# A change to a kernel

A Trainium2 kernel in raw Bass. Each change is traced through the code before it is run; then its result is given, and at the end why.

## The inputs

The reference program's inputs, by name, type and shape:

~~~text
L0_attn_hidden_states: float32 [4, 512, 256]
L0_attn_w_qkv: float32 [768, 256]
L0_attn_w_o: float32 [256, 256]
L0_ffn_Wg: float32 [256, 8]
L0_ffn_w1: float32 [8, 256, 1024]
L0_ffn_w2: float32 [8, 1024, 256]
~~~

## The kernel

This version passes the check below. Parts that the changes do not touch are left out, as marked.

~~~python
import itertools
from contextlib import ExitStack
import concourse.bass as bass
from concourse import mybir
F32 = mybir.dt.float32
F32R = mybir.dt.float32r
BF16 = mybir.dt.bfloat16
F16 = mybir.dt.float16
I32 = mybir.dt.int32
ALU = mybir.AluOpType
ACT = mybir.ActivationFunctionType
AX_X = mybir.AxisListType.X
P = 128
BATCH, SEQ, D = 4, 512, 256
TOK = BATCH * SEQ
T = TOK // P
DK = D // P
FF = 1024
FT = FF // P
E, K = 8, 2
CAP = -(-5 * TOK * K // (4 * E))
ST = CAP // P
LC = E * ST
# ... lines 24 to 27 left out
ROW = D + E
class Chain:
    def __init__(self, engine, semaphore):
        self.engine, self.semaphore, self.count = engine, semaphore, 0
    def __call__(self, *instructions):
        for instruction in instructions:
            self.count += 1
            instruction.then_inc(self.semaphore, 1)
        self.engine.wait_ge(self.semaphore, self.count)
class Constants:
    def __init__(self, nc, enter):
        def sb(name, shape, dtype=F32):
            return enter(nc.sbuf_tensor(name, shape, dtype))
        self.identity = sb("identity", [P, P])
        self.identity_bf = sb("identity_bf", [P, P], BF16)
        self.earlier = sb("earlier", [P, P], BF16)
        self.ones_wide = sb("ones_wide", [P, 2 * P], BF16)
        self.ones = self.ones_wide[:, 0:P]
        self.mean_of = sb("mean_of", [P, P])
        self.gate = sb("gate", [P, DK, E])
        self.lane = sb("lane", [P, P], F16)
        self.slot_tile = sb("slot_tile", [P, LC])
        self.rank = sb("rank", [P, E])
        self.first_tile = sb("first_tile", [P, E])
# ... lines 52 to 59 left out
    def fill(self, pool):
# ... lines 61 to 82 left out
        HALF_ROWS = P // 2
        for half in range(2):
            rows = slice(half * HALF_ROWS, (half + 1) * HALF_ROWS)
            pool.wait_ge(self.filled, 15 + 6 * half)
            for part in range(2):
# ... lines 88 to 90 left out
                pool.affine_select(self.hide_half[rows, part, :], self.hide_half[rows, part, :], [[-1, P]], ALU.is_ge, NEG,
                                   base=at, channel_multiplier=1).then_inc(self.filled, 1)
                pool.affine_select(self.hide_half_t[rows, part, :], self.hide_half_t[rows, part, :], [[1, P]], ALU.is_ge, NEG,
                                   base=-at, channel_multiplier=-1).then_inc(self.filled, 1)
# ... lines 95 to 104 stand in the diff
        self.scratch = enter(nc.sbuf_tensor(f"{tag}_scratch", [P, T], F32))
        self.offset = enter(nc.sbuf_tensor(f"{tag}_offset", [P, T], F32))
        self.has_moments = enter_semaphore(nc.semaphore(f"{tag}_has_moments"))
        self.has_offset = enter_semaphore(nc.semaphore(f"{tag}_has_offset"))
        self.half_filled = enter_semaphore(nc.semaphore(f"{tag}_half_filled"))
    def statistics(self, v, chain, loaded, first, count):
        v.wait_ge(loaded, 16)
        for t in range(first, first + count):
            last = v.bn_stats(self.stats[:, t, :], self.x[:, t, :])
        chain(last)
        self.aggregate(v, first, count)
    def aggregate(self, v, first, count):
        for t in range(first, first + count):
# ... lines 118 to 128 stand in the diff
        chain(pool.tensor_tensor(scratch, scratch, variance, ALU.mult))
        chain(pool.tensor_scalar(scratch, scratch, -0.5, 1.5, ALU.mult, ALU.add))
        chain(pool.tensor_tensor(inverse, inverse, scratch, ALU.mult))
        chain(pool.tensor_tensor(scratch, mean, inverse, ALU.mult))
        pool.tensor_scalar(self.offset[:], scratch, -1.0, 0.0, ALU.mult, ALU.add).then_inc(self.has_offset, 1)
    def rows(self, act, first, count, normed):
        act.wait_ge(self.has_offset, 1)
# ... lines 136 to 141 stand in the diff
        self.hi = enter(nc.sbuf_tensor("aw_hi", [P, 16, P], F32R))
        self.lo = enter(nc.sbuf_tensor("aw_lo", [P, 16, P], F32R))
        self.loaded = enter(nc.semaphore("aw_loaded"))
        self.turned = enter(nc.semaphore("aw_turned"))
        self.hi_done = enter(nc.semaphore("aw_hi_done"))
# ... lines 147 to 153 left out
    def part(self, tile, k):
        return tile[:, 8 * k:8 * k + 8, :].rearrange("p (n i) c -> p n (i c)", n=2)
def spin(pe, const, bank, count):
    for _ in range(count):
# ... lines 158 to 164 stand in the diff
        def sb(name, shape, dtype=F32, enter=enter):
            return enter(nc.sbuf_tensor(f"{tag}_{name}", shape, dtype))
        def sem(name):
            return enter(nc.semaphore(f"{tag}_{name}"))
        gather_index = sb("gather_index", [P, LC], I32)
        add_index = sb("add_index", [P, LC], I32)
        gather_now = [sb(f"gather_now{i}", [P, ST], I32) for i in range(2)]
        add_now = [sb(f"add_now{i}", [P, ST], I32) for i in range(2)]
# ... lines 173 to 180 stand in the diff
        xt_hi = sb("xt_hi", [P, DK, CAP], F32R)
        xt_lo = sb("xt_lo", [P, DK, CAP], F32R)
        scaled = [sb(f"scaled{i}", [P, ST, D]) for i in range(2)]
        with ExitStack() as early:
# ... lines 185 to 194 stand in the diff
            best = eb("best", [P, T])
            chosen = eb("chosen", [P, K, T, E])
            below = eb("below", [P, T, E])
# ... lines 198 to 205 stand in the diff
            start = eb("start", [P, K, T, E])
            over = eb("over", [P, K * T])
            position = eb("position", [P, K * T])
            column = eb("column", [P, K * T])
# ... lines 210 to 215 stand in the diff
        h_lo = sb("h_lo", [P, FT, CAP], F32R)
        w1_hi.append(sb("w1_hi1", [P, DK, FF], F32R))
# ... lines 218 to 220 left out
        ps_h = enter(nc.psum_tensor(f"{tag}_ps_h", [P, 2, 2, 512], F32))
        ps_o = enter(nc.psum_tensor(f"{tag}_ps_o", [P, 2, 512], F32))
        ps_x = enter(nc.psum_tensor(f"{tag}_ps_x", [P, 2, 512], F32))
        XB = [(0, 2), (2, 2), (4, 1)]
        CHUNK = SEQ // P
        x_loaded = [sem(f"x_loaded{c}") for c in range(T // CHUNK)]
        wg_loaded, x_copied = sem("wg_loaded"), sem("x_copied")
        normed, stored = [sem(f"normed{c}") for c in range(T // CHUNK)], sem("stored")
# ... lines 229 to 243 stand in the diff
        h_made, h_hi_done, h_split = sem("h_made"), sem("h_hi_done"), sem("h_split")
        o_made, o_scaled = sem("o_made"), sem("o_scaled")
        added, listed, turn = sem("added"), sem("listed"), sem("turn")
# ... lines 247 to 252 left out
        def _(sp):
            def load_rows(c):
                sp.dma_start(x[:, c * CHUNK:(c + 1) * CHUNK, :], row_tiles(x_rows, c * CHUNK, CHUNK)).then_inc(x_loaded[c], 16)
            if first_phase:
                load_rows(0)
# ... lines 258 to 269 stand in the diff
            for c in range(T // CHUNK):
                sp.wait_ge(normed[c], CHUNK)
                sp.dma_start(row_tiles(xn_rows, c * CHUNK, CHUNK)[:, :, 0:D], xn[:, c * CHUNK:(c + 1) * CHUNK, :]).then_inc(stored, 16)
# ... lines 273 to 275 left out
            with sp.Fori(1, E) as e:
                sp.wait_ge(w_split, e)
                sp.dma_start(w1_raw[:], w1[bass.ds(e, 1)].rearrange("o (k p) f -> p (o k) f", p=P)).then_inc(raw_loaded, 16)
                sp.dma_start(w2_raw[:], w2[bass.ds(e, 1)].rearrange("o (f p) c -> p (o f) c", p=P)).then_inc(raw_loaded, 16)
        @block.gpsimd
# ... lines 281 to 288 stand in the diff
                               ALU.mult).then_inc(exp_asked, 1)
            pool.wait_ge(half_ready, 1)
            pool.tensor_tensor(shares[:], exp_out[:], taken[:].rearrange("p e t -> p t e"), ALU.mult).then_inc(shares_ready, 1)
# ... lines 292 to 343 left out
            expert(E - 2, 0, True)
            expert(E - 1, 1, True)
            pool.wait_ge(added, 16 * LC)
# ... lines 347 to 368 stand in the diff
                    act.activation(aw.part(aw.hi, k), ps_h[:, k, :, :], ACT.Copy).then_inc(aw.hi_done, 1)
            def split_x(e, par, b):
                s, n = XB[b]
                act.wait_ge(x_turned, len(XB) * e + b + 1)
                act.activation(xt_hi[:, :, s * P:(s + n) * P],
                               ps_x[:, (par + b) % 2, :].rearrange("p (k c) -> p k c", k=DK)[:, :, 0:n * P],
                               ACT.Copy).then_inc(x_hi_done, 1)
# ... lines 376 to 404 left out
        def _(v):
            chain = Chain(v, chained)
            def split_w1(e, par):
                v.wait_ge(w_hi_done, 2 * e + 1)
                v.tensor_tensor(w1_lo[par][:], w1_raw[:], w1_hi[par][:].bitcast(F32), ALU.subtract)
            def split_w2(e, par):
                v.wait_ge(w_hi_done, 2 * e + 2)
                v.tensor_tensor(w2_lo[par][:], w2_raw[:], w2_hi[par][:].bitcast(F32), ALU.subtract).then_inc(w_split, 1)
            def statistics(c):
                norm.statistics(v, chain, x_loaded[c], c * CHUNK, CHUNK)
            if first_phase:
# ... lines 416 to 430 stand in the diff
                chain(v.tensor_tensor(equal[:], scores[:], top[:, k, :].unsqueeze(2).broadcast_to([P, T, E]), ALU.is_equal))
                chain(v.tensor_tensor(equal[:], equal[:], const.rank[:].unsqueeze(1).broadcast_to([P, T, E]), ALU.mult))
                chain(v.reduce_max(best[:], equal[:], AX_X))
                chain(v.tensor_tensor(chosen[:, k], equal[:], best[:].unsqueeze(2).broadcast_to([P, T, E]), ALU.is_equal))
                if k == 0:
                    chain(v.scalar_tensor_tensor(others[:], chosen[:, 0], NEG, logits[:], ALU.mult, ALU.add))
                    scores = others
# ... lines 438 to 458 stand in the diff
                  v.tensor_scalar_mul(best[:], best[:], 0.5))
            v.sem_inc(half_ready, 1)
# ... lines 461 to 463 left out
                chain(v.scalar_tensor_tensor(tile_no[:], position[:], float(a * P), tile_no[:], ALU.is_ge, ALU.add))
            chain(v.scalar_tensor_tensor(in_tile[:], tile_no[:], -float(P), position[:], ALU.mult, ALU.add),
# ... lines 466 to 477 stand in the diff
            v.tensor_scalar(gather_index[:], ps_x[:, 1, 0:LC], -1.0, 0.0, ALU.add, ALU.max).then_inc(rows_listed, 1)
            chain(v.tensor_scalar(numbers[:], ps_x[:, 1, 0:LC], 0.5, float(FAR), ALU.is_lt, ALU.mult))
            chain(v.tensor_tensor(numbers[:], numbers[:], ps_x[:, 1, 0:LC], ALU.add))
            v.tensor_scalar_add(add_index[:], numbers[:], -1.0).then_inc(list_kept, 1)
            def split_x(e, par, b):
                s, n = XB[b]
                v.wait_ge(x_hi_done, len(XB) * e + b + 1)
                v.tensor_tensor(xt_lo[:, :, s * P:(s + n) * P],
# ... lines 486 to 493 stand in the diff
                    v.tensor_tensor(aw.part(aw.lo, k), ps_h[:, k, :, :], aw.part(aw.hi, k).bitcast(F32),
# ... lines 495 to 502 stand in the diff
                    v.wait_ge(h_hi_done, 2 * FT * e + n + 1)
                    v.scalar_tensor_tensor(h_lo[:, f, a * HALF:(a + 1) * HALF], ps_h[:, f % 2, a, 0:HALF], 0.0,
# ... lines 505 to 513 left out
                expert(2 * i, 0, False)
                expert(2 * i + 1, 1, last)
# ... lines 516 to 554 stand in the diff
                pe.wait_ge(aw.loaded, 16 * 10)
                for k in range(DK):
                    for i in range(8):
                        last = pe.transpose(ps_h[:, k, i // 4, i % 4 * P:(i % 4 + 1) * P], aw.raw[:, i, k * P:(k + 1) * P],
# ... lines 559 to 566 stand in the diff
                    spin(pe, const, ps_o[:, 0, :], 8)
            last.then_inc(list_made, 1)
            spin(pe, const, ps_o[:, 0, :], 60)
            def turn_x(i, par, batches):
                e = 2 * i + par
                for b in batches:
                    s0, n = XB[b]
                    pe.wait_ge(gathered[par][b], 16 * n * (i + 1))
                    pe.wait_ge(x_split, len(XB) * e + b + 1)
                    for k in range(DK):
                        for s in range(n):
                            at = k * 2 * P + s * P
                            last = pe.transpose(ps_x[:, (par + b) % 2, at:at + P],
                                                xg[par][:, s0 + s, k * P:(k + 1) * P], const.identity[:])
                    last.then_inc(x_turned, 1)
# ... lines 582 to 616 left out
                expert(i, 0, False)
                expert(i, 1, last)
# ... lines 619 to 625 stand in the diff
    UNITS = BATCH * HEADS // GROUP
    PER_BATCH = HEADS // GROUP
    TILES = UNITS // 2
    PAIRS = 4
    SLOTS = 4
    MAX_SLOT = 3
    STACKS = 3
    KEY_AT = [sum(SEQ - i * P for i in range(kt)) for kt in range(QT + 1)]
    WIDTH = KEY_AT[QT]
    KEY_STEPS = [(0,), (1,), (2, 3)]
    FIRST = -(PER_BATCH + 1)
    def batch_work(v):
        b, at = (v - FIRST) // PER_BATCH, (v - FIRST) % PER_BATCH
# ... lines 639 to 641 left out
    def step_plan(v):
        S = [[("scores", v + 2, n)] if 0 <= v + 2 < UNITS else [] for n in range(6)]
        N = [[("keys", v, i // 3, i % 3)] if 0 <= v < UNITS else [] for i in range(6)]
        work = batch_work(v)
# ... lines 646 to 658 stand in the diff
            return (b, k) if v < UNITS else None
        return None
    PLAN = [("normalize", 0)]
    for v in range(FIRST, UNITS):
# ... lines 663 to 678 stand in the diff
    FRONT_A, FRONT_V = counted(FRONT, by_scalar), counted(FRONT, by_vector)
    KEYS_A, KEYS_V = counted(KEYS, by_scalar), counted(KEYS, by_vector)
    HI = [item for item in PLAN if item[0] in ("rows", "stacks") or (item[0] == "turns" and item[2] is not None)]
    FRONT_AT = {item: n for n, item in enumerate(FRONT)}
    KEYS_AT = {item: n for n, item in enumerate(KEYS)}
# ... lines 684 to 688 left out
    with ExitStack() as stack:
        enter = stack.enter_context
        def sb(name, shape, dtype=F32, enter=enter):
            return enter(nc.sbuf_tensor(f"at_{name}", shape, dtype))
        def sem(name):
            return enter(nc.semaphore(f"at_{name}"))
        w_hi, w_lo = aw.hi, aw.lo
        xn = sb("xn", [P, QT, D])
# ... lines 697 to 704 stand in the diff
        max_t = [sb(f"max_t{i}", [8, SEQ]) for i in range(2)]
        no_max = sb("no_max", [8, SEQ])
# ... lines 707 to 712 left out
        moments = sb("moments", [P, T, 2])
# ... lines 714 to 720 left out
        def front_banks(item):
            n = FRONT_AT[item] % 2
            return ps_front[:, 2 * n:2 * n + 2, :]
# ... lines 724 to 732 left out
        front_made, front_a, front_v = sem("front_made"), sem("front_a"), sem("front_v")
        keys_made, keys_a, keys_v = sem("keys_made"), sem("keys_a"), sem("keys_v")
        hi_done, stack_in, max_in = sem("hi_done"), sem("stack_in"), sem("max_in")
        half_made, max_reset = sem("half_made"), sem("max_reset")
        minus_ready, cleared, rows_normed = sem("minus_ready"), sem("cleared"), sem("rows_normed")
# ... lines 738 to 743 stand in the diff
            def load_rows(g):
# ... lines 745 to 750 stand in the diff
                    sp.wait_ge(keys_made, KEYS_AT[("keys", 2 * (f - STACKS) + 1, 1, 2)] + 1)
                    for odd in range(2):
# ... lines 753 to 839 left out
        def _(act):
# ... lines 841 to 845 left out
            def rows(b):
                halves(("rows", b), xt[:, 0, :, :])
# ... lines 848 to 874 left out
            def outputs(v, before):
                item = ("outputs", v, before)
# ... lines 877 to 887 stand in the diff
            def low(item, to, hi):
                for half in range(2):
                    v_.wait_ge(hi_done, HI_DONE[item] - 1 + half)
# ... lines 891 to 912 left out
            def rows(b):
                low(("rows", b), xt[:, 1, :, :], xt[:, 0, :, :])
# ... lines 915 to 953 left out
            def project(b):
                item = ("project", b)
                tiles = slice(QT * b, QT * (b + 1))
                v_.wait_ge(front_made, FRONT_AT[item] + 1)
                v_.tensor_tensor(flat(x[:, tiles, :]), flat(front_banks(item)), flat(x[:, tiles, :]), ALU.add).then_inc(front_v, 1)
# ... lines 959 to 970 stand in the diff
                n = FRONT_AT[item]
                if n >= 2:
                    if FRONT_A[n - 2] > 0:
                        pe.wait_ge(front_a, FRONT_A[n - 2])
                    if FRONT_V[n - 2] > 0:
                        pe.wait_ge(front_v, FRONT_V[n - 2])
                return front_banks(item)
# ... lines 978 to 989 left out
            def rows(b):
                banks = claim_front(("rows", b))
                for k in range(DK):
                    for j in range(QT):
                        if k == 0:
                            if b == 0:
                                pe.wait_ge(normal_ready, j + 1)
                            else:
                                pe.wait_ge(rows_normed, QT * (b - 1) + j + 1)
                        last = pe.transpose(banks[:, k, j * P:(j + 1) * P], xn[:, j, k * P:(k + 1) * P], const.identity[:])
                    last.then_inc(half_made if k == 0 else front_made, 1)
# ... lines 1001 to 1089 left out
            def project(b):
# ... lines 1091 to 1093 left out
                for t in range(QT):
                    at = slice(t * P, (t + 1) * P)
                    for k in range(DK):
                        hi, lo = (w[:, 8 * k + 6:8 * k + 8, :].rearrange("p a c -> p (a c)") for w in (w_hi, w_lo))
# ... lines 1098 to 1110 stand in the diff
    after_first = nc.dram_tensor("after_first", (TOK, D), F32, kind="Internal").ap()
    normed_rows = nc.dram_tensor("normed_rows", (TOK, ROW), F32, kind="Internal").ap()
    with ExitStack() as stack:
        const = Constants(nc, stack.enter_context)
# ... lines 1115 to 1124 stand in the diff
    import numpy as _np
    import concourse.bacc as _bacc
    from concourse import mybir as _mybir
# ... lines 1128 to 1130 left out
    for name in _INS:
        a = _np.ascontiguousarray(inputs[name])
        arrays[f"in_{name}_dram"] = a
        args.append(nc.dram_tensor(f"in_{name}_dram", a.shape, _mybir.dt.from_np(a.dtype), kind="ExternalInput").ap())
    shape, dtype = _OUT
    args.append(nc.dram_tensor("out_0_dram", shape, _mybir.dt.from_np(_np.dtype(dtype)), kind="ExternalOutput").ap())
# ... lines 1137 to 1139 left out
~~~

## The check

Each version is built for the chip and then run in the instruction-level simulator with its race detector on. The run must end, and the outputs must be finite and agree with the reference within bounds. A version can fail by a data race, a semaphore race, a deadlock, NaN or inf, wrong values, a read of memory that it has not written, or a refusal by the build. The simulator fills memory that was never written with NaN and refuses most reads of bytes that still belong to an earlier tile.

## Change 1, to the kernel above

~~~diff
--- before.py
+++ after.py
@@ -95,10 +95,10 @@
         pool.wait_ge(self.filled, 27)
         pool.sem_inc(self.ready, 1)
 class Norm:
-    def __init__(self, nc, enter, enter_semaphore, tag, x, xn, stats):
+    def __init__(self, nc, enter, enter_semaphore, tag, x, xn, stats, moments):
         self.x, self.xn = x, xn
         self.stats = stats
-        self.moments = enter(nc.sbuf_tensor(f"{tag}_moments", [P, T, 2], F32))
+        self.moments = moments
         self.variance = enter(nc.sbuf_tensor(f"{tag}_variance", [P, T], F32))
         self.minus_half = enter(nc.sbuf_tensor(f"{tag}_minus_half", [P, T], F32))
         self.inverse = enter(nc.sbuf_tensor(f"{tag}_inverse", [P, T], F32))
@@ -118,11 +118,12 @@
             v.bn_aggr(self.moments[:, t, :], self.stats[:, t, :]).then_inc(self.has_moments, 1)
     def fill(self, pool):
         pool.memset(self.minus_half[:], -0.5).then_inc(self.half_filled, 1)
-    def inverses(self, pool, chain):
+    def inverses(self, pool, chain, counted):
         mean = self.moments[:, :, 0]
         variance, inverse, scratch = self.variance[:], self.inverse[:], self.scratch[:]
         pool.wait_ge(self.half_filled, 1)
-        pool.wait_ge(self.has_moments, T)
+        if counted:
+            pool.wait_ge(self.has_moments, T)
         chain(pool.tensor_scalar(variance, self.moments[:, :, 1], 1.0, EPS, ALU.mult, ALU.add))
         chain(pool.tensor_tensor(inverse, variance, self.minus_half[:], ALU.pow))
         chain(pool.tensor_tensor(scratch, inverse, inverse, ALU.mult))
@@ -136,6 +137,14 @@
         for t in range(first, first + count):
             act.activation(self.xn[:, t, :], self.x[:, t, :], ACT.Identity, bias=self.offset[:, t:t + 1],
                            scale=self.inverse[:, t:t + 1]).then_inc(normed, 1)
+class Router:
+    def __init__(self, nc, enter, tag):
+        self.logits = enter(nc.sbuf_tensor(f"{tag}_logits", [P, T, E], F32))
+        self.moments = enter(nc.sbuf_tensor(f"{tag}_moments", [P, T, 2], F32))
+class FirstWeights:
+    def __init__(self, nc, enter):
+        self.hi = enter(nc.sbuf_tensor("first_w1_hi", [P, DK, FF], F32R))
+        self.lo = enter(nc.sbuf_tensor("first_w1_lo", [P, DK, FF], F32R))
 class AttentionWeights:
     def __init__(self, nc, enter):
         self.raw = enter(nc.sbuf_tensor("aw_raw", [P, 8, D], F32))
@@ -158,7 +167,7 @@
         pe.matmul(bank[:, 0:2 * P], const.ones, const.ones_wide[:], start=True, stop=True)
 def row_tiles(rows, first, count):
     return rows[first * P:(first + count) * P, :].rearrange("(t p) c -> p t c", p=P)
-def feed_forward(nc, const, tag, x, stats, x_rows, sum_rows, xn_rows, Wg, w1, w2, first_phase, rows_stored, aw=None, w_qkv=None,
+def feed_forward(nc, const, tag, x, stats, router, first_w, x_rows, sum_rows, xn_rows, Wg, w1, w2, first_phase, rows_stored, aw=None, w_qkv=None,
                  w_o=None):
     with ExitStack() as stack:
         enter = stack.enter_context
@@ -173,8 +182,8 @@
         gate_now = [sb(f"gate_now{i}", [P, ST, 1]) for i in range(2)]
         w1_raw = sb("w1_raw", [P, DK, FF])
         w2_raw = sb("w2_raw", [P, FT, D])
-        w1_hi = [sb("w1_hi0", [P, DK, FF], F32R)]
-        w1_lo = [sb("w1_lo0", [P, DK, FF], F32R)]
+        w1_hi = [first_w.hi]
+        w1_lo = [first_w.lo]
         w2_hi = [sb("w2_hi0", [P, FT, D], F32R)]
         w2_lo = [sb("w2_lo0", [P, FT, D], F32R)]
         xg = [sb(f"xg{i}", [P, ST, ROW]) for i in range(2)]
@@ -185,10 +194,13 @@
             def eb(name, shape, dtype=F32):
                 return sb(name, shape, dtype, early.enter_context)
             xn = eb("xn", [P, T, D])
-            x_t = eb("x_t", [P, DK, TOK])
-            norm = Norm(nc, early.enter_context, enter, tag, x, xn, stats)
+            if first_phase:
+                x_t = eb("x_t", [P, DK, TOK])
+                logits_t = eb("logits_t", [P, SEQ])
+                wide_gate = eb("wide_gate", [P, DK, 32])
+            norm = Norm(nc, early.enter_context, enter, tag, x, xn, stats, router.moments)
             wg = eb("wg", [P, DK, E])
-            logits = eb("logits", [P, T, E])
+            logits = router.logits
             others = eb("others", [P, T, E])
             top = eb("top", [P, K, T])
             equal = eb("equal", [P, T, E])
@@ -198,8 +210,7 @@
             exp_in = eb("exp_in", [P, T, E])
             exp_out = eb("exp_out", [P, T, E])
             shares = eb("shares", [P, T, E])
-            taken = eb("taken", [P, E, T])
-            taken_bf = eb("taken_bf", [P, E, T], BF16)
+            taken = eb("taken", [P, E, T], BF16)
             running = eb("running", [P, E * T])
             before_bf = eb("before_bf", [P, E, T], BF16)
             product = eb("product", [P, K, T, E])
@@ -210,6 +221,7 @@
             tile_no = eb("tile_no", [P, K * T])
             in_tile = eb("in_tile", [P, K * T])
             numbers = eb("numbers", [P, LC])
+            slots = eb("slots", [P, LC], F16)
             of_tile = eb("of_tile", [P, K * T, LC], F16)
             of_lane = eb("of_lane", [P, K * T, P], F16)
         h_hi = sb("h_hi", [P, FT, CAP], F32R)
@@ -229,15 +241,16 @@
         turned, x_t_ready = sem("turned"), sem("x_t_ready")
         gate_mean, gate_centred = sem("gate_mean"), sem("gate_centred")
         half_ready, shares_ready, gated = sem("half_ready"), sem("shares_ready"), sem("gated")
-        tiles_ready = sem("tiles_ready")
         PARTS = 4
         PART = K * T // PARTS
-        logits_made = sem("logits_made")
+        logits_made, logits_t_made, logits_t_kept = sem("logits_made"), sem("logits_t_made"), sem("logits_t_kept")
+        wide_clear, slots_made = sem("wide_clear"), sem("slots_made")
         below_ready, exp_asked, exp_done = sem("below_ready"), sem("exp_asked"), sem("exp_done")
         taken_ready, positions_made = sem("taken_ready"), sem("positions_made")
         lane_ready, list_made, list_kept = sem("lane_ready"), sem("list_made"), sem("list_kept")
         rows_listed = sem("rows_listed")
         chained, pool_chained = sem("chained"), sem("pool_chained")
+        w1_loaded, w2_loaded = sem("w1_loaded"), sem("w2_loaded")
         raw_loaded, w_hi_done, w_split = sem("raw_loaded"), sem("w_hi_done"), sem("w_split")
         staged, gathered, x_turned = sem("staged"), [[sem(f"gathered{i}_{b}") for b in range(3)] for i in range(2)], sem("x_turned")
         x_hi_done, x_split = sem("x_hi_done"), sem("x_split")
@@ -258,12 +271,10 @@
                 sp.dma_start(wg[:], Wg.rearrange("(k p) e -> p k e", p=P)).then_inc(wg_loaded, 16)
                 for c in range(1, T // CHUNK):
                     load_rows(c)
+                sp.dma_start(w1_raw[:], w1[0].rearrange("(k p) f -> p k f", p=P)).then_inc(w1_loaded, 16)
+            sp.dma_start(w2_raw[:], w2[0].rearrange("(f p) c -> p f c", p=P)).then_inc(w2_loaded, 16)
+            if first_phase:
                 aw.load(sp, w_qkv, w_o)
-            def load_expert(e):
-                sp.dma_start(w1_raw[:], w1[e].rearrange("(k p) f -> p k f", p=P)).then_inc(raw_loaded, 16)
-                sp.dma_start(w2_raw[:], w2[e].rearrange("(f p) c -> p f c", p=P)).then_inc(raw_loaded, 16)
-            load_expert(0)
-            if first_phase:
                 for c in range(T // CHUNK):
                     sp.wait_ge(x_loaded[c], 16)
                     sp.dma_start(row_tiles(sum_rows, c * CHUNK, CHUNK), x[:, c * CHUNK:(c + 1) * CHUNK, :]).then_inc(x_copied, 16)
@@ -281,8 +292,10 @@
         def _(pool):
             if first_phase:
                 const.fill(pool)
+                pool.memset(wide_gate[:], 0.0).then_inc(wide_clear, 1)
+            pool.tensor_copy(slots[:], const.slot_tile[:]).then_inc(slots_made, 1)
             norm.fill(pool)
-            norm.inverses(pool, Chain(pool, pool_chained))
+            norm.inverses(pool, Chain(pool, pool_chained), first_phase)
             pool.wait_ge(norm.has_offset, 1)
             pool.wait_ge(below_ready, 1)
             pool.tensor_tensor(exp_in[:], below[:], norm.inverse[:].unsqueeze(2).broadcast_to([P, T, E]),
@@ -347,22 +360,37 @@
         @block.scalar
         def _(act):
             def split_w1(e, par):
-                act.wait_ge(raw_loaded, 32 * (e + 1))
+                act.wait_ge(raw_loaded, 32 * e)
                 act.activation(w1_hi[par][:], w1_raw[:], ACT.Copy).then_inc(w_hi_done, 1)
             def split_w2(e, par):
                 act.activation(w2_hi[par][:], w2_raw[:], ACT.Copy).then_inc(w_hi_done, 1)
-            for n in range(DK * BATCH):
-                g, k = n // DK, n % DK
-                act.wait_ge(turned, n + 1)
-                act.activation(x_t[:, k, g * SEQ:(g + 1) * SEQ], ps_h[:, n // 2 % 2, n % 2, :], ACT.Copy).then_inc(x_t_ready, 1)
-            for c in range(2):
-                norm.rows(act, c * CHUNK, CHUNK, normed[c])
-            act.wait_ge(exp_asked, 1)
-            act.activation(exp_out[:], exp_in[:], ACT.Exp).then_inc(exp_done, 1)
-            for c in range(2, T // CHUNK):
-                norm.rows(act, c * CHUNK, CHUNK, normed[c])
-            split_w1(0, 0)
-            split_w2(0, 0)
+            def rows(first, end):
+                for c in range(first, end):
+                    norm.rows(act, c * CHUNK, CHUNK, normed[c])
+            def exponentials():
+                act.wait_ge(exp_asked, 1)
+                act.activation(exp_out[:], exp_in[:], ACT.Exp).then_inc(exp_done, 1)
+            if first_phase:
+                for n in range(DK * BATCH):
+                    g, k = n // DK, n % DK
+                    if n == 6:
+                        act.wait_ge(w1_loaded, 16)
+                        act.activation(w1_hi[0][:], w1_raw[:], ACT.Copy).then_inc(w_hi_done, 1)
+                    act.wait_ge(turned, n + 1)
+                    act.activation(x_t[:, k, g * SEQ:(g + 1) * SEQ], ps_h[:, n // 2 % 2, n % 2, :], ACT.Copy).then_inc(x_t_ready, 1)
+                act.wait_ge(logits_t_made, 1)
+                act.activation(logits_t[0:96, :], ps_o[0:96, 0, :], ACT.Copy).then_inc(logits_t_kept, 1)
+                rows(0, 2)
+                exponentials()
+                rows(2, BATCH)
+                act.wait_ge(w2_loaded, 16)
+                split_w2(0, 0)
+            else:
+                exponentials()
+                rows(0, BATCH)
+                act.wait_ge(w2_loaded, 16)
+                act.sem_inc(w_hi_done, 1)
+                split_w2(0, 0)
             if first_phase:
                 for k in range(DK):
                     act.wait_ge(aw.turned, k + 1)
@@ -416,15 +444,21 @@
                 statistics(0)
                 statistics(1)
                 v.wait_ge(gate_mean, 1)
-                v.tensor_tensor(const.gate[:], wg[:], ps_o[:, 0, 0:E].unsqueeze(1).broadcast_to([P, DK, E]),
-                                ALU.subtract).then_inc(gate_centred, 1)
+                v.wait_ge(wide_clear, 1)
+                chain(v.tensor_tensor(const.gate[:], wg[:], ps_x[:, 0, 0:E].unsqueeze(1).broadcast_to([P, DK, E]), ALU.subtract))
+                v.tensor_copy(wide_gate[:, :, 0:E], const.gate[:]).then_inc(gate_centred, 1)
                 statistics(2)
                 statistics(3)
-            else:
-                norm.aggregate(v, 0, T)
+                split_w1(0, 0)
             v.wait_ge(const.ready, 1)
-            v.wait_ge(logits_made, 1)
-            chain(v.tensor_copy(logits[:].rearrange("p t e -> p (t e)"), ps_o[:, 1, 0:T * E]))
+            v.wait_ge(slots_made, 1)
+            if first_phase:
+                by_batch = logits[:].rearrange("p (g j) e -> p g j e", g=BATCH)
+                v.wait_ge(logits_made, 1)
+                v.tensor_copy(logits[:, 3 * CHUNK:, :].rearrange("p t e -> p (t e)"), ps_x[:, 0, E:E + CHUNK * E])
+                v.wait_ge(logits_made, 2)
+                chain(v.tensor_copy(by_batch[:, 0:3],
+                                    ps_o[:, 1, :].rearrange("p (j g s) -> p g j s", j=CHUNK, g=BATCH)[:, 0:3, :, 0:E]))
             scores = logits
             for k in range(K):
                 chain(v.reduce_max(top[:, k, :], scores[:], AX_X))
@@ -438,21 +472,21 @@
             v.tensor_tensor(below[:], logits[:], top[:, 0, :].unsqueeze(2).broadcast_to([P, T, E]),
                             ALU.subtract).then_inc(below_ready, 1)
             chain(v.tensor_tensor(taken[:].rearrange("p e t -> p t e"), chosen[:, 0], chosen[:, 1], ALU.add))
-            chain(v.tensor_copy(taken_bf[:], taken[:]))
             chain(v.tensor_tensor_scan(running[:], const.not_first[:].rearrange("p e t -> p (e t)"),
                                        taken[:].rearrange("p e t -> p (e t)"), 0.0, ALU.mult, ALU.add))
             v.tensor_tensor(before_bf[:].rearrange("p e t -> p (e t)"), running[:],
                             taken[:].rearrange("p e t -> p (e t)"), ALU.subtract).then_inc(taken_ready, 1)
+            all_pairs = [P, K, T, E]
+            chain(v.tensor_tensor(start[:].rearrange("p k t e -> p (k t) e"), chosen[:].rearrange("p k t e -> p (k t) e"),
+                                  const.first_tile[:].unsqueeze(1).broadcast_to([P, K * T, E]), ALU.mult))
+            chain(v.reduce_sum(column[:], start[:].rearrange("p k t e -> p (k t) e"), AX_X))
+            v.wait_ge(positions_made, 1)
+            ranks = ps_x[:, 0, 0:E * T].rearrange("p (e t) -> p t e", e=E)
+            v.tensor_tensor(product[:], chosen[:], ranks.unsqueeze(1).broadcast_to(all_pairs), ALU.mult).then_inc(chained, 1)
+            chain.count += 1
             v.wait_ge(exp_done, 1)
-            v.wait_ge(positions_made, 1)
-            all_pairs = [P, K, T, E]
-            ranks = ps_x[:, 0, 0:E * T].rearrange("p (e t) -> p t e", e=E)
-            chain(v.tensor_tensor(product[:], chosen[:], ranks.unsqueeze(1).broadcast_to(all_pairs), ALU.mult),
-                  v.tensor_tensor(start[:].rearrange("p k t e -> p (k t) e"), chosen[:].rearrange("p k t e -> p (k t) e"),
-                                  const.first_tile[:].unsqueeze(1).broadcast_to([P, K * T, E]), ALU.mult),
-                  v.reduce_sum(best[:], exp_out[:], AX_X))
+            chain(v.reduce_sum(best[:], exp_out[:], AX_X))
             chain(v.reduce_sum(position[:], product[:].rearrange("p k t e -> p (k t) e"), AX_X),
-                  v.reduce_sum(column[:], start[:].rearrange("p k t e -> p (k t) e"), AX_X),
                   v.reciprocal(best[:], best[:]))
             chain(v.tensor_scalar(tile_no[:], position[:], float(P), None, ALU.is_ge),
                   v.tensor_scalar(over[:], position[:], float(CAP), float(2 * LC), ALU.is_ge, ALU.mult),
@@ -466,12 +500,8 @@
                   v.tensor_tensor(column[:], column[:], tile_no[:], ALU.add))
             token = const.token1[:].rearrange("p k t -> p (k t)")
             for n in range(K * T):
-                if n % PART == 0:
-                    part = slice(n, n + PART)
-                    v.tensor_tensor(of_tile[:, part], const.slot_tile[:].unsqueeze(1).broadcast_to([P, PART, LC]),
-                                    column[:, part].unsqueeze(2).broadcast_to([P, PART, LC]), ALU.is_equal).then_inc(tiles_ready, 1)
-                v.tensor_scalar(of_lane[:, n, :], const.lane[:], in_tile[:, n:n + 1], token[:, n:n + 1], ALU.is_equal,
-                                ALU.mult).then_inc(lane_ready, 1)
+                v.tensor_scalar(of_tile[:, n, :], slots[:], column[:, n:n + 1], token[:, n:n + 1], ALU.is_equal, ALU.mult)
+                v.tensor_scalar(of_lane[:, n, :], const.lane[:], in_tile[:, n:n + 1], None, ALU.is_equal).then_inc(lane_ready, 1)
             v.wait_ge(list_made, 1)
             for e in range(2):
                 v.tensor_scalar(gather_now[e][:], ps_x[:, 1, e * ST:(e + 1) * ST], -1.0, 0.0, ALU.add, ALU.max).then_inc(rows_listed, 1)
@@ -486,8 +516,6 @@
                                 ps_x[:, (par + b) % 2, :].rearrange("p (k c) -> p k c", k=DK)[:, :, 0:n * P],
                                 xt_hi[:, :, s * P:(s + n) * P].bitcast(F32), ALU.subtract).then_inc(x_split, 1)
             v.sem_inc(x_split, 2)
-            split_w1(0, 0)
-            split_w2(0, 0)
             if first_phase:
                 for k in range(DK):
                     v.wait_ge(aw.hi_done, k + 1)
@@ -495,8 +523,10 @@
                                     ALU.subtract).then_inc(h_split, 2)
             else:
                 v.sem_inc(h_split, 4)
-            for b in range(len(XB)):
-                split_x(0, 0, b)
+            split_x(0, 0, 0)
+            split_w2(0, 0)
+            split_x(0, 0, 1)
+            split_x(0, 0, 2)
             def expert(e, par, last):
                 for n in range(2 * FT):
                     f, a = n // 2, n % 2
@@ -516,39 +546,52 @@
             expert_loop(v, pair)
         @block.tensor
         def _(pe):
-            def group_logits(g):
+            def wide_logits(g):
                 pe.wait_ge(x_t_ready, DK * (g + 1))
-                for t in range(g * CHUNK, (g + 1) * CHUNK):
-                    for k in range(DK):
-                        last = pe.matmul(ps_o[:, 1, t * E:(t + 1) * E], x_t[:, k, t * P:(t + 1) * P], const.gate[:, k, :],
-                                         start=(k == 0), stop=(k == DK - 1))
+                for k in range(DK):
+                    last = pe.matmul(ps_o[32 * g:32 * g + 32, 0, :], wide_gate[:, k, :], x_t[:, k, g * SEQ:(g + 1) * SEQ],
+                                     start=(k == 0), stop=(k == DK - 1), skip_group_check=True)
                 return last
             pe.wait_ge(const.turn_ready, 3)
-            spin(pe, const, ps_x[:, 1, :], 16 if first_phase else 10)
-            for g in range(BATCH):
-                if first_phase:
+            if first_phase:
+                spin(pe, const, ps_x[:, 1, :], 16)
+                for g in range(BATCH):
                     pe.wait_ge(x_loaded[g], 16)
-                for k in range(DK):
-                    n = DK * g + k
-                    if n >= 4:
-                        pe.wait_ge(x_t_ready, n - 3)
-                    for j in range(SEQ // P):
-                        last = pe.transpose(ps_h[:, n // 2 % 2, n % 2, j * P:(j + 1) * P],
-                                            x[:, g * (SEQ // P) + j, k * P:(k + 1) * P], const.identity[:])
-                    last.then_inc(turned, 1)
-                if first_phase and g == 1:
-                    pe.wait_ge(wg_loaded, 16)
                     for k in range(DK):
-                        last = pe.matmul(ps_o[:, 0, 0:E], const.mean_of[:], wg[:, k, :], start=(k == 0), stop=(k == DK - 1))
-                    last.then_inc(gate_mean, 1)
-                    pe.wait_ge(gate_centred, 1)
-                if g > 0:
-                    group_logits(g - 1)
-            group_logits(BATCH - 1).then_inc(logits_made, 1)
+                        n = DK * g + k
+                        if n >= 4:
+                            pe.wait_ge(x_t_ready, n - 3)
+                        for j in range(CHUNK):
+                            last = pe.transpose(ps_h[:, n // 2 % 2, n % 2, j * P:(j + 1) * P],
+                                                x[:, g * CHUNK + j, k * P:(k + 1) * P], const.identity[:])
+                        last.then_inc(turned, 1)
+                    if g == 0:
+                        spin(pe, const, ps_x[:, 1, :], 12)
+                    if g == 1:
+                        pe.wait_ge(wg_loaded, 16)
+                        for k in range(DK):
+                            last = pe.matmul(ps_x[:, 0, 0:E], const.mean_of[:], wg[:, k, :], start=(k == 0), stop=(k == DK - 1))
+                        last.then_inc(gate_mean, 1)
+                        spin(pe, const, ps_x[:, 1, :], 6)
+                        pe.wait_ge(gate_centred, 1)
+                    if g > 0:
+                        last = wide_logits(g - 1)
+                last.then_inc(logits_t_made, 1)
+                pe.wait_ge(x_t_ready, DK * BATCH)
+                for t in range(CHUNK):
+                    at = (BATCH - 1) * SEQ + t * P
+                    for k in range(DK):
+                        last = pe.matmul(ps_x[:, 0, (t + 1) * E:(t + 2) * E], x_t[:, k, at:at + P], const.gate[:, k, :],
+                                         start=(k == 0), stop=(k == DK - 1))
+                last.then_inc(logits_made, 1)
+                pe.wait_ge(logits_t_kept, 1)
+                for j in range(CHUNK):
+                    last = pe.transpose(ps_o[:, 1, j * P:j * P + 96], logits_t[0:96, j * P:(j + 1) * P], const.identity[0:96, 0:96])
+                last.then_inc(logits_made, 1)
             pe.wait_ge(const.ready, 1)
             spin(pe, const, ps_x[:, 1, :], 40)
             pe.wait_ge(taken_ready, 1)
-            pe.matmul(ps_x[:, 0, 0:E * T], const.earlier[:], taken_bf[:].rearrange("p e t -> p (e t)"), start=True, stop=False)
+            pe.matmul(ps_x[:, 0, 0:E * T], const.earlier[:], taken[:].rearrange("p e t -> p (e t)"), start=True, stop=False)
             pe.matmul(ps_x[:, 0, 0:E * T], const.ones, before_bf[:].rearrange("p e t -> p (e t)"),
                       start=False, stop=True).then_inc(positions_made, 1)
             if first_phase:
@@ -559,8 +602,6 @@
                                             const.identity[:])
                     last.then_inc(aw.turned, 1)
             for n in range(K * T):
-                if n % PART == 0:
-                    pe.wait_ge(tiles_ready, n // PART + 1)
                 pe.wait_ge(lane_ready, n + 1)
                 last = pe.matmul(ps_x[:, 1, 0:LC], of_lane[:, n, :], of_tile[:, n, :], start=(n == 0), stop=(n == K * T - 1))
                 if n % PART == PART - 1 and n < K * T - 1:
@@ -619,7 +660,7 @@
             expert_loop(pe, pair)
             if first_phase:
                 spin(pe, const, ps_x[:, 1, :], 40)
-def attention(nc, const, x, stats, x_rows, out_rows, aw, rows_stored):
+def attention(nc, const, x, stats, router, first_w, x_rows, out_rows, aw, w1, rows_stored):
     HEADS, HD, STACK = 16, 16, 64
     QT = SEQ // P
     GROUP = 4
@@ -646,13 +687,18 @@
         unit = v + 1 if 0 <= v + 1 < UNITS else None
         turns = [("turns", unit, head_turn(v))] if unit is not None or head_turn(v) else []
         outputs = [("outputs", v - 1, v - 2)] if 0 <= v - 1 < UNITS else []
-        project = [("project", (v - 7) // PER_BATCH)] if v >= 7 and v % PER_BATCH == 3 and v < UNITS else []
+        project = [("project", (v - 7) // PER_BATCH)] if v >= 7 and v % PER_BATCH == 3 and v < UNITS - 1 else []
         b = (v - FIRST + 1) // PER_BATCH
         normal = [("normalize", b)] if (v - FIRST + 1) % PER_BATCH == 0 and 0 < b < BATCH else []
         if v < -1:
-            return normal + work + sum(S, [])
-        return (normal + S[0] + N[0] + S[1] + N[1] + turns + N[2] + S[2] + N[3] + S[3] + work + outputs + S[4] + N[4] + S[5] +
-                N[5] + project)
+            return work + sum(S, []) + normal
+        if v == UNITS - 2:
+            return (N[0] + [("turn_x", 0)] + N[1] + turns + N[2] + [("logits", 0)] + N[3] + outputs + [("weights",)] + N[4] +
+                    [("turn_x", 1)] + N[5] + [("project", BATCH - 2)])
+        if v == UNITS - 1:
+            return N[0] + [("logits", 1)] + N[1] + N[2] + [("turn_x", 2)] + N[3] + outputs + N[4] + [("logits", 2)] + N[5]
+        return (N[0] + S[0] + S[1] + N[1] + S[2] + N[2] + S[3] + N[3] + normal + turns + N[4] + S[4] + project +
+                outputs + S[5] + work + N[5])
     def head_turn(v):
         if v >= PER_BATCH and v % 2 == 0:
             b, k = (v - PER_BATCH) // PER_BATCH, v % PER_BATCH // 2
@@ -663,16 +709,16 @@
         PLAN += step_plan(v)
     last = BATCH - 1
     PLAN += [("turns", None, (last, 0)), ("outputs", UNITS - 1, UNITS - 2), ("outputs", None, UNITS - 1),
-             ("turns", None, (last, 1)), ("project", last)]
-    FRONT_USERS = ("rows", "values_in", "stacks", "scores", "turns", "project")
+             ("turns", None, (last, 1)), ("project", last), ("turn_x", last), ("logits", last)]
+    FRONT_USERS = ("rows", "values_in", "stacks", "scores", "turns", "project", "turn_x", "logits")
     FRONT = [item for item in PLAN if item[0] in FRONT_USERS]
     KEYS = [item for item in PLAN if item[0] in ("keys", "outputs")]
     def by_scalar(item):
         what = item[0]
-        return what in ("values_in", "keys") or (what in ("turns", "outputs") and item[1] is not None)
+        return what in ("values_in", "keys", "turn_x") or (what in ("turns", "outputs") and item[1] is not None)
     def by_vector(item):
         what = item[0]
-        return what in ("rows", "stacks", "scores", "project") or (what in ("turns", "outputs") and item[2] is not None
+        return what in ("rows", "stacks", "scores", "project", "logits") or (what in ("turns", "outputs") and item[2] is not None
                                                                                and item[2] != -1)
     def counted(users, by):
         return list(itertools.accumulate(int(by(item)) for item in users))
@@ -697,8 +743,10 @@
         xt = sb("xt", [P, 2, DK, SEQ], F32R)
         pre_hi = sb("pre_hi", [P, 2, SEQ], F32R)
         pre_lo = sb("pre_lo", [P, 2, SEQ], F32R)
-        q_stack = [sb(f"q_stack{i}", [P, PAIRS, SEQ], F32R) for i in range(STACKS)]
-        k_stack = [sb(f"k_stack{i}", [P, PAIRS, SEQ], F32R) for i in range(STACKS)]
+        q_stack = [sb(f"q_stack{i}", [P, PAIRS, SEQ], F32R) for i in range(STACKS - 1)]
+        k_stack = [sb(f"k_stack{i}", [P, PAIRS, SEQ], F32R) for i in range(STACKS - 1)]
+        q_stack.append(first_w.hi[:].rearrange("p k (a c) -> p (k a) c", c=SEQ))
+        k_stack.append(first_w.lo[:].rearrange("p k (a c) -> p (k a) c", c=SEQ))
         v_ones = [sb(f"v_ones{i}", [P, QT, HEADS, 32]) for i in range(2)]
         maxima = [sb(f"maxima{i}", [P, QT, 2, 2]) for i in range(2)]
         minus_max = [sb(f"minus_max{i}", [P, QT, 2, 2, 2]) for i in range(2)]
@@ -738,6 +786,9 @@
         variance_ready, root_ready, normal_ready = sem("variance_ready"), sem("root_ready"), sem("normal_ready")
         stacks_ready, ones_ready = sem("stacks_ready"), sem("ones_ready")
         chained, pool_chained, out_ready = sem("chained"), sem("pool_chained"), sem("out_ready")
+        w1_loaded, w1_hi_done = sem("w1_loaded"), sem("w1_hi_done")
+        w1_raw = aw.raw[:].rearrange("p (k a) c -> p k (a c)", k=DK)
+        x_t = xn[:].rearrange("p (k a) c -> p k (a c)", k=DK)
         block = enter(nc.Block())
         @block.sync
         def _(sp):
@@ -745,6 +796,7 @@
                 sp.dma_start(x[:, QT * g:QT * (g + 1), :], row_tiles(x_rows, QT * g, QT)).then_inc(x_loaded[g], 16)
             for g in range(BATCH):
                 load_rows(g)
+            sp.dma_start(w1_raw, w1[0].rearrange("(k p) f -> p k f", p=P)).then_inc(w1_loaded, 16)
             def stacks(f):
                 item = ("stacks", f)
                 if f >= STACKS:
@@ -877,11 +929,19 @@
                 if v is not None:
                     act.wait_ge(keys_made, KEYS_AT[item] + 1)
                     act.activation(o_t[v % 2][:], keys_banks(item)[:, 0, :], ACT.Copy).then_inc(keys_a, 1)
+            def turn_x(b):
+                item = ("turn_x", b)
+                act.wait_ge(front_made, FRONT_AT[item] + 1)
+                act.activation(x_t, front_banks(item), ACT.Copy).then_inc(front_a, 1)
+            def weights():
+                act.wait_ge(w1_loaded, 16)
+                act.wait_ge(keys_made, KEYS_AT[("keys", 2 * (TILES - 3) + 1, 1, 2)] + 1)
+                act.activation(first_w.hi[:], w1_raw, ACT.Copy).then_inc(w1_hi_done, 1)
             for item in PLAN:
                 what, of = item[0], item[1:]
-                if what in ("rows", "stacks", "values_in", "turns", "keys", "outputs"):
+                if what in ("rows", "stacks", "values_in", "turns", "keys", "outputs", "turn_x", "weights"):
                     {"rows": rows, "stacks": stacks, "values_in": values_in, "turns": turns, "keys": keys,
-                     "outputs": outputs}[what](*of)
+                     "outputs": outputs, "turn_x": turn_x, "weights": weights}[what](*of)
         @block.vector
         def _(v_):
             chain = Chain(v_, chained)
@@ -959,12 +1019,23 @@
                 v_.wait_ge(front_v, FRONT_V[FRONT_AT[item]])
                 v_.sem_inc(out_ready, 1)
                 for t in range(QT * b, QT * (b + 1)):
-                    v_.bn_stats(stats[:, t, :], x[:, t, :])
+                    last = v_.bn_stats(stats[:, t, :], x[:, t, :])
+                chain(last)
+                for t in range(QT * b, QT * (b + 1)):
+                    v_.bn_aggr(router.moments[:, t, :], stats[:, t, :])
+            def logits(b):
+                item = ("logits", b)
+                v_.wait_ge(front_made, FRONT_AT[item] + 1)
+                v_.tensor_copy(router.logits[:, QT * b:QT * (b + 1), :].rearrange("p t e -> p (t e)"),
+                               front_banks(item)[:, 0, 0:QT * E]).then_inc(front_v, 1)
+            def weights():
+                v_.wait_ge(w1_hi_done, 1)
+                v_.tensor_tensor(first_w.lo[:], w1_raw, first_w.hi[:].bitcast(F32), ALU.subtract)
             for item in PLAN:
                 what, of = item[0], item[1:]
-                if what in ("normalize", "rows", "stacks", "scores", "turns", "outputs", "project"):
+                if what in ("normalize", "rows", "stacks", "scores", "turns", "outputs", "project", "logits", "weights"):
                     {"normalize": normalize, "rows": rows, "stacks": stacks, "scores": scores, "turns": turns,
-                     "outputs": outputs, "project": project}[what](*of)
+                     "outputs": outputs, "project": project, "logits": logits, "weights": weights}[what](*of)
         @block.tensor
         def _(pe):
             def claim_front(item):
@@ -1098,13 +1169,28 @@
                         last = three(banks[:, t // 2, t % 2 * D:(t % 2 + 1) * D], (heads_t_hi[:, k, at], hi),
                                      (heads_t_hi[:, k, at], lo), (heads_t_lo[:, k, at], hi), first=(k == 0), end=(k == DK - 1))
                 last.then_inc(front_made, 1)
+            def turn_x(b):
+                banks = claim_front(("turn_x", b))
+                pe.wait_ge(out_ready, b + 1)
+                for k in range(DK):
+                    for j in range(QT):
+                        last = pe.transpose(banks[:, k, j * P:(j + 1) * P], x[:, QT * b + j, k * P:(k + 1) * P], const.identity[:])
+                last.then_inc(front_made, 1)
+            def logits(b):
+                banks = claim_front(("logits", b))
+                pe.wait_ge(front_a, FRONT_A[FRONT_AT[("turn_x", b)]])
+                for t in range(QT):
+                    for k in range(DK):
+                        last = pe.matmul(banks[:, 0, t * E:(t + 1) * E], x_t[:, k, t * P:(t + 1) * P], const.gate[:, k, :],
+                                         start=(k == 0), stop=(k == DK - 1))
+                last.then_inc(front_made, 1)
             pe.wait_ge(const.ready, 1)
             spin(pe, const, ps_keys[:, 0, :], 70)
             for item in PLAN:
                 what, of = item[0], item[1:]
-                if what != "normalize":
+                if what not in ("normalize", "weights"):
                     {"rows": rows, "stacks": stacks, "values_in": values_in, "scores": scores, "turns": turns,
-                     "keys": keys, "outputs": outputs, "project": project}[what](*of)
+                     "keys": keys, "outputs": outputs, "project": project, "turn_x": turn_x, "logits": logits}[what](*of)
 def macaron_kernel(nc, hidden, w_qkv, w_o, Wg, w1, w2, out):
     x_rows = hidden.rearrange("b s c -> (b s) c")
     out_rows = out.rearrange("b s c -> (b s) c")
@@ -1115,10 +1201,12 @@
         x = stack.enter_context(nc.sbuf_tensor("x", [P, T, D], F32))
         stats = stack.enter_context(nc.sbuf_tensor("stats", [P, T, 6], F32))
         rows_stored = stack.enter_context(nc.semaphore("rows_stored"))
+        router = Router(nc, stack.enter_context, "router")
+        first_w = FirstWeights(nc, stack.enter_context)
         aw = AttentionWeights(nc, stack.enter_context)
-        feed_forward(nc, const, "first", x, stats, x_rows, after_first, normed_rows, Wg, w1, w2, True, None, aw, w_qkv, w_o)
-        attention(nc, const, x, stats, after_first, out_rows, aw, rows_stored)
-        feed_forward(nc, const, "second", x, stats, None, out_rows, normed_rows, Wg, w1, w2, False, rows_stored)
+        feed_forward(nc, const, "first", x, stats, router, first_w, x_rows, after_first, normed_rows, Wg, w1, w2, True, None, aw, w_qkv, w_o)
+        attention(nc, const, x, stats, router, first_w, after_first, out_rows, aw, w1, rows_stored)
+        feed_forward(nc, const, "second", x, stats, router, first_w, None, out_rows, normed_rows, Wg, w1, w2, False, rows_stored)
 _INS = ["L0_attn_hidden_states", "L0_attn_w_qkv", "L0_attn_w_o", "L0_ffn_Wg", "L0_ffn_w1", "L0_ffn_w2"]
 _OUT = ((BATCH, SEQ, D), "float32")
 def kernel(**inputs):
~~~

### Trace

1. Hunks in order.
- Norm: `moments` passed in; the `has_moments` wait only if `counted`.
- New `Router` (logits, moments) and `FirstWeights` (hi, lo), at kernel scope.
- feed_forward: `w1_hi[0]`/`w1_lo[0]` = `first_w`; `x_t`, `logits_t`, `wide_gate` first phase only; `taken` bf16; `slots` F16; new semaphores, `tiles_ready` dropped.
- sync: expert 0 loads go to `w1_loaded`, `w2_loaded`; `aw.load` follows them.
- pool: `wide_gate` memset, `slots` copy.
- scalar: `raw_loaded` wait is `32 * e`; w1 hi copy at n==6; `logits_t` copy from `ps_o` bank 0.
- vector: gate mean read from `ps_x` bank 0; logits gathered by two copies; ranking reordered; `of_tile` per n; splits moved.
- tensor: `wide_logits` into `ps_o[32g:32g+32, 0]`; batch 3 logits into `ps_x[:, 0]`; transposes into `ps_o[:, 1]`.
- attention: new plan with turn_x, logits, weights; third stacks alias `first_w`; `w1_raw` aliases `aw.raw`; `x_t` aliases `xn`.

2. Weight semaphores. Only the `Fori(1, E)` loop now feeds `raw_loaded`: e=1 gives 32, e=7 gives 224, matching `32 * e`. `w_hi_done`: first phase, copy at n==6 gives 1, `split_w2(0, 0)` gives 2. Second phase, `act.sem_inc(w_hi_done, 1)` gives 1, then 2. Vector waits `2e+1`, `2e+2` agree. Is the n==6 copy blocking? It needs only the DMA on `w1_loaded`. Overwrite of `w1_raw` at e=1 needs `w_split >= 1`, raised by vector `split_w2(0, 0)`, later in the vector FIFO than `split_w1(0, 0)` and after `w_hi_done >= 2`. The PE waits before the expert matmuls are left out.

3. Gate. `wide_gate` is zeroed on pool, and `v.wait_ge(wide_clear, 1)` precedes the copy into columns 0:8. The subtract is chained before the copy. PE waits `gate_centred` before `wide_logits(0)`. The spins in between write `ps_x` bank 1, the vector read is bank 0: no conflict.

4. `wide_logits(g)`, g=0,1,2: lhsT [128,32], rhs [128,512], outputs at partitions 0, 32, 64, 512 fp32 columns, one bank, different quadrants. Partitions 0..95 are all written; partition 32g+e holds expert e of batch g. The scalar copy waits `logits_t_made`, attached to the last matmul; matmuls finish in program order per the Trainium skill, TensorE: Matmul & The Clock Gate. Batch 3 goes to `ps_x[:, 0, 8:40]` (t=0: 8:16, t=3: 32:40), each group closed before the next start; vector reads `E:E + CHUNK * E` = 8:40 after `logits_made` 1.

5. Transposes: `ps_o[:, 1, j*128 : j*128+96]` from `logits_t[0:96, j*128:(j+1)*128]`. Column j*128 + 32g + e holds token j*128+p of batch g, expert e. Written columns: 0..95, 128..223, 256..351, 384..479. Columns 96..127, 224..255, 352..383 and 480..511 are not written by them.

6. The gathering copy. Source: `ps_o[:, 1, :].rearrange("p (j g s) -> p g j s", j=CHUNK, g=BATCH)`; s = 512/16 = 32; the output order is p, g, j, s, shape [128,4,4,32]. The index `[:, 0:3, :, 0:E]` therefore cuts g to 0..2, keeps all j, and s to 0..7. Does it touch unwritten columns? Address = j*128 + g*32 + s: j=0,g=0 gives 0..7; j=1,g=2 gives 192..199; j=3,g=2 gives 448..455. All lie inside step 5's written ranges. Destination `by_batch[:, 0:3]` is [128,3,4,8] in order p g j e, tile t = 4g+j. Shapes and meaning agree.

7. The unchained copy into `logits[:, 12:]` carries no increment. The next vector instruction is the chained copy of step 6, whose completion is awaited before `reduce_max` reads `logits`. The Trainium skill, VectorE: DVE Perf Modes, warns that same-engine read-after-write is unsafe back to back and says one intervening op or a semaphore removes it; both stand here. PE rewrites `ps_x[:, 0, 0:128]` only after `taken_ready`, many chained steps later.

8. Ranking. `chain(taken)` precedes the scan; `taken_ready` comes after both, so PE's bf16 read of `taken` is ordered. Values 0/1 are exact in bf16; running counts up to 16 also. `product` increments `chained` by hand with `chain.count += 1`; the next `chain` waits count+1, covering it. `best` is overwritten after its chained readers. Tokens up to 2048 now sit in F16 `of_tile`: exact. `slots` holds 0..39: exact. `of_tile[n]` has no increment, `lane_ready` is on the following vector instruction; with both on the FIFO vector queue the wait n+1 covers it. First-phase `slots` copy: it reads `const.slot_tile` after `fill` ends with `pool.wait_ge(self.filled, 27)`.

9. Moved `split_w2(0, 0)` between `split_x(0,0,0)` and `(0,0,1)`. It waits `w_hi_done >= 2` from scalar, issued before scalar's `split_x`; no cycle through `x_hi_done`. `w2_lo[0]` is not an early buffer.

10. Plan, UNITS=16, PER_BATCH=4, FIRST=-5. project: v=7→0, v=11→1, v=14→2 (special), last→3 in the tail; v=15 excluded. At v=14,15: S empty (v+2≥16); b=(v+6)//4 is 5, so no normal; work belongs to batch 4. Nothing is dropped. turns: v=14 kept; v=15 has unit None and odd v. turn_x(0),(1) at v=14, (2) at v=15 after project 2, (3) after project 3; `out_ready >= b+1` is reachable each time. head_turn (2,1) falls at v=14 before project 2; (1,1) at v=10 before project 1. In ordinary steps project now precedes outputs(v-1,v-2): project 0 at v=7 needs only the turns at v=4,6. Do those turns have their outputs? head_turn (0,0) at v=4 precedes outputs(3,2); it uses units 0,1, finished by outputs(2,1) at v=3. (0,1) at v=6 needs unit 3, finished at v=5. Keys come before scores and turns in a step; the bodies with their slot waits are left out.

11. `x_t` over `xn`. normalize(3) at v=6, rows(3) at v=7, long before v=14. Rewrite of `x_t` by turn_x(b+1) waits `front_made` past logits(b), which is earlier in FRONT. PE logits waits `front_a` for turn_x(b). Shapes [128,2,512] match.

12. Stack 2 over `first_w`: shape [128,4,512]. TILES=8, slot 2 serves f=2,5; f=5 is read last by unit 11, and `weights` waits `("keys", 11, 1, 2)`. Vector lo write waits `w1_hi_done`, after that. `w1_raw` over `aw.raw` [128,2,1024]: the DMA has no wait; its earlier readers were in the first block, so it rests on the block boundary.

13. Second phase: pool reads `router.moments` with no wait, vector reads `router.logits`; both written in the attention block, the last `bn_aggr` with no increment. Ordering rests on the boundary between blocks, whose behaviour the Trainium skill does not say. The dropped `aggregate` takes only `has_moments` with it. Space: `first_w` replaces two 8 KiB stacks in attention; first phase grows by about 2.3 KiB; the total cannot be formed.

14. Weighing. No printed line gives a certain fault. Possible ones, in order: a race report on `logits[:, 12:]` or `of_tile`, which lack their own increment; an unseen wait upset by the reordered plan. The riskiest new access is the strided read of `ps_o[:, 1]`, closed by `v.wait_ge(logits_made, 2)` and the index `[:, 0:3, :, 0:E]`, which stays inside written columns. The forecast is a pass, with moderate confidence.

Verdict before the run: it passes the check (chance of passing: 57 in 100).

### Result

The version passed the check. It also gave the right result on a Trainium2 chip.

## Why change 1 passed

A near version failed with a semaphore race:

~~~text
SemaphoreRace: Activation (I-552) waits for semaphore $144 first_raw_loaded >= 16, which can be met by SP (I-57) (incremented it to 16) and also by SP (I-58) (incremented it to 32): on hardware the wait may pass after either.
~~~

From that version to this one:

~~~diff
--- before.py
+++ after.py
@@ -251,4 +251,5 @@
         rows_listed = sem("rows_listed")
         chained, pool_chained = sem("chained"), sem("pool_chained")
+        w1_loaded, w2_loaded = sem("w1_loaded"), sem("w2_loaded")
         raw_loaded, w_hi_done, w_split = sem("raw_loaded"), sem("w_hi_done"), sem("w_split")
         staged, gathered, x_turned = sem("staged"), [[sem(f"gathered{i}_{b}") for b in range(3)] for i in range(2)], sem("x_turned")
@@ -271,6 +272,6 @@
                 for c in range(1, T // CHUNK):
                     load_rows(c)
-                sp.dma_start(w1_raw[:], w1[0].rearrange("(k p) f -> p k f", p=P)).then_inc(raw_loaded, 16)
-            sp.dma_start(w2_raw[:], w2[0].rearrange("(f p) c -> p f c", p=P)).then_inc(raw_loaded, 16)
+                sp.dma_start(w1_raw[:], w1[0].rearrange("(k p) f -> p k f", p=P)).then_inc(w1_loaded, 16)
+            sp.dma_start(w2_raw[:], w2[0].rearrange("(f p) c -> p f c", p=P)).then_inc(w2_loaded, 16)
             if first_phase:
                 aw.load(sp, w_qkv, w_o)
@@ -359,7 +360,6 @@
         @block.scalar
         def _(act):
-            LOADS_0 = 32 if first_phase else 16
             def split_w1(e, par):
-                act.wait_ge(raw_loaded, LOADS_0 + 32 * e)
+                act.wait_ge(raw_loaded, 32 * e)
                 act.activation(w1_hi[par][:], w1_raw[:], ACT.Copy).then_inc(w_hi_done, 1)
             def split_w2(e, par):
@@ -375,5 +375,5 @@
                     g, k = n // DK, n % DK
                     if n == 6:
-                        act.wait_ge(raw_loaded, 16)
+                        act.wait_ge(w1_loaded, 16)
                         act.activation(w1_hi[0][:], w1_raw[:], ACT.Copy).then_inc(w_hi_done, 1)
                     act.wait_ge(turned, n + 1)
@@ -384,10 +384,10 @@
                 exponentials()
                 rows(2, BATCH)
-                act.wait_ge(raw_loaded, 32)
+                act.wait_ge(w2_loaded, 16)
                 split_w2(0, 0)
             else:
                 exponentials()
                 rows(0, BATCH)
-                act.wait_ge(raw_loaded, 16)
+                act.wait_ge(w2_loaded, 16)
                 act.sem_inc(w_hi_done, 1)
                 split_w2(0, 0)
~~~

The weakest place was the split of expert 0's loads: in the first phase `w1_raw` is now read alone, at `n == 6`, while the `w2_raw` DMA issued right behind it may still be in flight. The line that keeps it right is `act.wait_ge(w1_loaded, 16)`, on a semaphore that one DMA alone raises; `w2_loaded` does the same for `split_w2(0, 0)`.

The near version put both loads on `raw_loaded` and waited `act.wait_ge(raw_loaded, 16)`. The message names that wait (I-552) and two SP increments, I-57 to 16 and I-58 to 32, the first two increments of the first phase's `raw_loaded`, which in that version are the `w1[0]` and `w2[0]` loads. The rule comes from the message and from the Trainium skill, DMA: Bandwidth & Descriptors: with two DMAs in flight on one semaphore, the later one's engine completions can fill the count before the earlier has landed. On a chip the copy into `w1_hi[0]` could read stale bytes (not run).

The starting kernel shared `raw_loaded` too, protected by `32 * (e + 1)`, the full count of both loads. The loop keeps that: `32 * e` is 32 at e=1 and 224 at e=7, and the next pair is held by `sp.wait_ge(w_split, e)`.

The trace in hindsight. Step 2 decided it: its counts 32 and 224 hold, though it never asked why expert 0 needs two semaphores, and step 14 named the `ps_o[:, 1]` read as riskiest instead. Step 8's "running counts up to 16" is loose only if the scan is not reset; `not_first` is left out. Three statements are false in detail, none bearing on the result. Step 10 puts the work of v=14 and v=15 in batch 4, but `(v - FIRST) // PER_BATCH` is 5 at v=15; both lie past the last batch. Step 10 also says that keys come before scores and turns, but only `N[0]` precedes `S[0]`, and `N[4]` and `N[5]` follow `turns`. Step 13's growth of about 2.3 KiB counts `logits_t`, `wide_gate` and `slots` but not the dropped 512-byte fp32 `taken`; the net is about 1.8 KiB.

Steps 2, 8, 10, 12 and 13 rested on left-out lines: PE's expert waits, `slot_tile`, `batch_work`, the attention bodies, the block boundary. The run raised no race on `logits[:, 12:]`, `of_tile`, `router.moments` or the aliased `w1_raw`, and the build found space; the chip run gave the right result.

To carry over. When a change makes a consumer wait for one of two DMAs that used to be awaited together, check whether the wait's semaphore is raised by that DMA alone; a shared semaphore is safe only when every increment that the wait does not count is ordered after the wait or after the increments that it counts.
